# A change to a kernel

A Trainium2 kernel in raw Bass. Each change is traced through the code before it is run; then its result is given, and at the end why.

## The inputs

From the reference program:

~~~python
kernel_name = 'mk_hybrid_d1_jaxref_r8_3c020f'
~~~

The reference program's inputs, by name, type and shape:

~~~text
L0_attn_a_hidden_states: float32 [4, 512, 128]
L0_attn_a_rms1_w: float32 [128]
L0_attn_a_rms2_w: float32 [128]
L0_attn_a_in_proj_w: float32 [128, 512]
L0_attn_a_conv_w: float32 [256, 1, 4]
L0_attn_a_conv_b: float32 [256]
L0_attn_a_x_proj_w: float32 [256, 96]
L0_attn_a_dt_proj_w: float32 [64, 256]
L0_attn_a_dt_proj_b: float32 [256]
L0_attn_a_A_log: float32 [256, 16]
L0_attn_a_D_skip: float32 [256]
L0_attn_a_out_proj_w: float32 [256, 128]
L0_attn_a_router_w: float32 [128, 8]
L0_attn_a_Wg: float32 [8, 128, 512]
L0_attn_a_Wu: float32 [8, 128, 512]
L0_attn_a_Wd: float32 [8, 512, 128]
L0_attn_b_W_dq: float32 [64, 128]
L0_attn_b_W_uq: float32 [128, 64]
L0_attn_b_W_dkv: float32 [64, 128]
L0_attn_b_W_uk: float32 [128, 64]
L0_attn_b_W_uv: float32 [128, 64]
L0_attn_b_W_o: float32 [128, 128]
L0_ffn_w_gate: int32 [384, 128]
L0_ffn_w_up: int32 [384, 128]
L0_ffn_w_down: int32 [128, 384]
~~~

## The kernel

This version passes the check below. Parts that the changes do not touch are left out, as marked.

~~~python
from contextlib import ExitStack
import concourse.bass as bass
from concourse import mybir
F32 = mybir.dt.float32
BF16 = mybir.dt.bfloat16
F32R = mybir.dt.float32r
I32 = mybir.dt.int32
U32 = mybir.dt.uint32
ALU = mybir.AluOpType
ACT = mybir.ActivationFunctionType
AX = mybir.AxisListType.X
P = 128
EPS = 1e-5
NEG = -1.0e38
class Chain:
    def __init__(self, eng, sem):
        self.eng, self.sem, self.n = eng, sem, 0
    def link(self, ins):
        self.n += 1
        ins.then_inc(self.sem, 1)
        self.eng.wait_ge(self.sem, self.n)
def build(nc, x_in, rms1_w, rms2_w, in_proj_w, conv_w, conv_b, x_proj_w, dt_proj_w, dt_proj_b,
          A_log, D_skip, out_proj_w, router_w, Wg, Wu, Wd, W_dq, W_uq, W_dkv, W_uk, W_uv, W_o,
          w_gate, w_up, w_down, out):
    NB, L, D = x_in.shape
    NT = NB * L // P
    TB = L // P
# ... lines 28 to 37 left out
    NH, HS = 16, D // 16
# ... lines 39 to 47 left out
    with ctx:
        def sb(name, shape, dt=F32):
            return ctx.enter_context(nc.sbuf_tensor(name, shape, dt))
        def sem(name):
            return ctx.enter_context(nc.semaphore(name))
        ps = ctx.enter_context(nc.psum_tensor("ps", [P, 8, 512], F32))
        def bank(k, n=1):
            return ps[:, k, :] if n == 1 else ps[:, k:k + n, :]
# ... lines 56 to 180 left out
        SL = 3
        onesr = carve([L], BF16)
        zeror = carve([L], BF16)
# ... lines 184 to 190 left out
        qp = carve([2, 3, L], BF16)
        qr = carve([2, L])
        xA = carve([L])
        rs = carve([TB, NH])
        yn = carve([TB, D])
        assert at[0] <= 11 * 1024 - SPARE
        at[0] = 11 * 1024 - SPARE
        kz = carve([SL, 2, NH // 2, L], BF16)
        vv = carve([NB, TB, NH, 32])
        fsg = carve([2, L])
        assert at[0] <= HIDDEN_AT
        at[0] = HIDDEN_AT
        fhh = carve([2, HT, L])
        assert at[0] == LATE_AT
        pt = carve([2, 4, L])
        ot = carve([4, L])
# ... lines 207 to 212 stand in the diff
        yb = carve([YR, D])
        assert at[0] <= rows_at
        at[0] = rows_at
        xg0 = carve([NBLK, NROW])
        at[0] = rows_at + (2 * 3 * L) // 2 + 2 * L + L
        xg1 = carve([NBLK, NROW])
        sg = carve([2, FF])
        hs = carve([2, FF])
        wst = carve([2, 2, FF])
        gt = carve([2, TB, 2, D])
        assert at[0] <= 11 * 1024 - SPARE + 2 * (2 * (NH // 2) * L) // 2
        xg = (xg0, xg1)
        gtl = ot[:, :, :].rearrange("p u l -> p (u l)").rearrange("p (b j k d) -> p b j k d", b=2, j=TB, k=2)
# ... lines 226 to 229 left out
        def kslot(b):
            return (SL - 1 - b) % SL
# ... lines 232 to 264 left out
        s_kz = sem("key_rows_cleared")
# ... lines 266 to 303 left out
        s_u2 = sem("up_done")
# ... lines 305 to 311 left out
        s_cb = sem("expert_outputs_added")
        s_dst = sem("block_targets_ready")
        s_xr = sem("residual_added")
        s_fn = sem("ffn_normalised")
        s_ft = sem("ffn_transposed")
        s_fxT = sem("ffn_xT_ready")
        s_fg = sem("ffn_gate_done")
        s_fu = sem("ffn_up_done")
        s_fs = sem("ffn_silu_done")
        s_fh = sem("ffn_hidden_ready")
        s_fd = sem("ffn_down_done")
        s_fa = sem("ffn_added")
        s_an = sem("attn_normalised")
        s_at = sem("attn_transposed")
        s_axT = sem("attn_xT_ready")
        s_aq = sem("attn_qk_done")
        s_av = sem("attn_v_done")
        s_qh = sem("first_part_ready")
        s_qr = sem("rest_ready")
        s_qp = sem("parts_ready")
        s_qk = [[sem(f"{w}_rows_placed{b}") for w in "qk"] for b in range(NB)]
        s_qz = [sem(f"q_zeros_placed{b}") for b in range(NB)]
        s_vv = sem("v_ready")
        s_s1 = sem("scores_q_major")
        s_mx = sem("row_max_ready")
        s_m3 = sem("max_parts_ready")
        s_mt = sem("max_transposed")
        s_mr = sem("max_rows_ready")
        s_mp = [[sem(f"max_rows_placed{b}_{q}") for q in range(2)] for b in range(NB)]
        s_s2 = sem("scores_k_major")
        s_ex = sem("exp_done")
        s_pv = sem("pv_done")
        s_ot = sem("o_copied")
        s_ott = sem("o_transposed")
        s_yn = sem("attn_divided")
        s_ya = sem("attn_added")
        block = ctx.enter_context(nc.Block())
        def wait(eng, s, n):
            if not isinstance(n, int) or n > 0:
                eng.wait_ge(s, n)
        def tiles(b):
            return slice(TB * b, TB * b + TB)
        max_rows = bank(7).bitcast(BF16)[0:6 * (NH // 4), 0:L]
        def ffn_input(p, b):
            return (xT[:, 0, :], xT[:, 1, :], xE[:, 0:L], xT[:, 0, :])[b] if p else h2T[:, b, :]
        def o_bank(b, qt):
            return 6 if b == NB - 1 and qt % 2 else 7
        def tiles_of(h):
            return slice(2 * TB * h, 2 * TB * h + 2 * TB)
        def state_of(b, n):
            return b * NS + n
        ON_POOL, POOL_LAG, SUM_LAG = ((1, 3, 6, 8, 11, 13), (1, 3, 6, 8, 11, 13), (5, 10), (1, 3, 6, 8, 11, 13)), 2, 2
        NST = NB * NS
        on_pool = [g for g in range(NST) if g % NS in ON_POOL[g // NS]]
        on_dve = [g for g in range(NST) if g not in on_pool]
        sums = []
        for g in range(NST):
            if g - SUM_LAG in on_pool:
                sums.append(g - SUM_LAG)
            if g in on_dve:
                sums.append(g)
# ... lines 373 to 386 left out
        loads.append((xpw[:, :, :], x_proj_w.rearrange("(e p) n -> p e n", p=P)))
        def turn(rows, cols=P):
            turn.n += 1
            k = [turn.n - 1 - g.start for g in PREPS if g.start < turn.n <= g.stop][0]
            return ps[0:rows, 7, k * P:k * P + cols]
# ... lines 392 to 394 left out
        for src, dst in ((0, wgT), (1, wuT), (2, None)):
            for t in range(HT):
                cs = slice(t * P, t * P + P)
                prep.append((turn(P), wflt[:, src, cs], ident[:], True,
                             wdT[:, t, :] if dst is None else dst[:, cs], 0))
        n0 = len(prep)
        prep += [(turn(QL), auq[:, 0:QL], ident[:], True, auqT[0:QL, :], 0),
                 (turn(P), ao[:, :], ident[:], True, aoT[:, :], 0),
                 (turn(P), adq[0:QL, :], auqT[0:QL, :], False, wqq[:], n0 + 1),
                 (turn(P), auqT[0:QL, :], adq[0:QL, :], False, aqqT[:, :], n0 + 1),
                 (turn(KVL), auv[:, 0:KVL], aoT[:, :], False, av[0:KVL, :], n0 + 2),
                 (turn(KVL), auk[:, 0:KVL], aqqT[:, :], False, akT[0:KVL, :], n0 + 4),
                 (turn(P), adkv[0:KVL, :], akT[0:KVL, :], False, mT[:], n0 + 6),
                 (turn(P), adkv[0:KVL, :], av[0:KVL, :], False, vx[:], n0 + 5)]
        NPREP = len(prep)
        turns = (((0, 0, 0), (0, 2, P)), ((1, 0, 0), (1, 2, P)), ((0, 1, 0), (1, 1, 2 * P)), ((0, 3, 0),), ((1, 3, 0),))
        TURNS = len(turns)
# ... lines 412 to 419 stand in the diff
                (5, 0): [("tile", 3, 1), ("f_add", 2)], (5, 1): [("tile", 3, 2), ("f_down", 3), ("f_add", 3)]}
        steps, later, use = [], [], []
        for a in range(NB * PAIRS + HP + LAG):
            b, j = divmod(a, PAIRS)
            for n in range(1, NB):
                if a == max(0, PAIRS * n - 10):
                    later += [("norm", n), None, ("normalise", n), ("turn", n), ("qk", n, 0), ("qk", n, 1), ("vals", n)]
            turn_n = 0
            for i in range(2):
                c = 2 * (a - HP - LAG) + i
                unit = 0 <= c < NB * UNITS
                for part in PATTERN[i]:
                    if part == "maxima":
                        if b < NB:
                            steps.append(("maxima", b, j, turn_n))
                        turn_n += 1
                    elif part in (0, 1):
# ... lines 437 to 444 stand in the diff
                                if o < NB - 1:
                                    later += [("f_norm", 1, o), ("f_normalise", 1, o), ("f_turn", 1, o)]
                    elif part == "use":
                        steps += use
                        use = []
                    elif later:
                        short = later.pop(0)
                        if short:
                            steps.append(short)
                            if short[0] in uses:
                                use = [(uses[short[0]],) + short[1:]]
                steps += ramp.get((a, i), [])
# ... lines 457 to 463 stand in the diff
                  6: [("rank",)], 7: [("slots",)], 8: [("add_r", 0)], 9: [("add_r", 1)], 10: [("add_r", 2)],
                  11: [("add_r", 3), ("prep", 0)], 12: [("prep", 1)], 13: [("prep", 2)], 14: [("prep", 3)],
                  15: [("prep", 4)], 16: [("prep", 5)],
                  1: [("h2turn", 0), ("targets", 0)], 22: [("targets", 1)],
                  27: [("combine", 0), ("f_norm", 0, 0)], 28: [("f_normalise", 0, 0)], 29: [("f_turn", 0, 0)],
                  30: [("combine", 1), ("f_norm", 0, 1)], 31: [("f_normalise", 0, 1)], 33: [("f_turn", 0, 1)],
# ... lines 470 to 476 stand in the diff
            items.append(("block", i))
            if i in tile_after:
                items.append(("tile",) + tile_after[i])
        NITEM = len(items)
        before = [("o_turn", last, 0), ("o_turn", last, 1)] + later
        in_ffn = {(0, 0): [("o_add", last, 0), ("o_turn", last, 2), ("o_add", last, 1)],
                   (0, 1): [("o_turn", last, 3), ("o_add", last, 2)], (0, 2): [("o_add", last, 3), ("f_norm", 1, 3)],
                  (1, 0): [("f_normalise", 1, 3)], (1, 1): [("f_turn", 1, 3)]}
        last_ffn = before + [event for events in in_ffn.values() for event in events]
        LOAD_1, X_FROM = 15, 7
        def item(*what):
            return items.index(what)
        def tile_number(p, b, f):
            return (p * NB + b - 2) * HT + f
        assert PREPS[-1].stop == NPREP
        def attend(parts, events):
            for name, *args in events:
                if name in parts:
                    parts[name](*args)
        @block.sync
        def _(sp):
            for b in range(NB):
                sp.dma_start(x[:, tiles(b), :], xd[b]).then_inc(s_x[b], 16)
            sp.wait_ge(s_w, 16 * len(loads))
# ... lines 501 to 506 left out
            ):
                sp.dma_start(dst, src).then_inc(s_aw, 16)
            sp.dma_start(wde[:, :, :].rearrange("p e (t d) -> p e t d", t=FT),
                         Wd.rearrange("e (t p) d -> p e t d", p=P)).then_inc(s_wd, 16)
            sp.wait_ge(s_zr, 1)
            for h in range(2):
                sp.dma_start(moe_rows[h].rearrange("(p q) d -> p q d", p=P),
                             blank).then_inc(s_zf, 16)
            sp.wait_ge(s_cv, NB)
            sp.wait_ge(s_cd, NB)
            sp.wait_ge(s_dtp, CT * NB)
            sp.dma_start(wgu[:, :, 0, :], Wg.rearrange("e p f -> p e f")).then_inc(s_wg, 16)
            sp.dma_start(wgu[:, :, 1, :], Wu.rearrange("e p f -> p e f")).then_inc(s_wu, 16)
            def load_blocks(h):
                sp.wait_ge(s_op, NB)
                sp.wait_ge(s_sc[h], 16 * 2 * TH)
                for q in range(len(CH) - 1):
                    sp.dma_start(xg[h][:, CH[q]:CH[q + 1], :],
                                 moe_rows[h][CH[q] * P:CH[q + 1] * P, :].rearrange("(b p) d -> p b d", p=P)
                                 ).then_inc(s_xg[h][q], 16)
            def load_outputs(b):
                h, c = divmod(b, HB)
                for k in range(YR):
                    sp.wait_ge(s_yst[k], 16 * len([i for i in range(NBLK * (h + 1)) if i % YR == k]))
                sp.dma_start(got[b], moe_out[h][2 * c * L:2 * (c + 1) * L, :].rearrange(
                    "(j p k) d -> p j k d", p=P, k=2)).then_inc(s_ga[b], 16)
            load_blocks(0)
            load_blocks(1)
            def place_ones(b):
                sp.wait_ge(s_rows, 1)
                sp.wait_ge(s_kz, b + 1)
                for r in range(2):
                    sp.dma_start(kz[64 * r + QR:64 * r + MR, kslot(b), r, :, :],
                                 onesr[0:3, :].unsqueeze(1).to_broadcast([3, PAIRS, L])).then_inc(s_ones[b], 16)
            def place_zeros(b):
                if b == 2:
                    sp.wait_ge(s_fu, tile_number(0, NB - 1, HT - 1) + 1)
                for r in range(2):
                    sp.dma_start(qq[64 * r + QR:64 * r + 64, b % SL, :, :],
                                 zeror[0:64 - QR, :].unsqueeze(1).to_broadcast([64 - QR, PAIRS, L])
# ... lines 547 to 555 stand in the diff
            def place_first(b, w):
                if b >= SL:
                    sp.wait_ge(s_s2, 2 * UNITS * (b - SL + 1))
                if w == 0 and b:
                    if b < SL:
                        place_ones(b)
                    place_zeros(b)
                sp.wait_ge(s_qh, 2 * b + w + 1)
                place(b, w, (0,))
            def place_rest(b, w):
                sp.wait_ge(s_qp, 2 * (2 * b + w) + 2)
                place(b, w, (1, 2))
            place_ones(0)
            place_zeros(0)
            load_outputs(0)
            load_outputs(1)
            parts = dict(qk=place_first, qk_rest=place_rest)
            for i in range(2 * NBLK):
                attend(parts, in_moe.get(i, []))
            load_outputs(2)
            load_outputs(3)
            attend(parts, steps)
            for b in range(NB):
                sp.wait_ge(s_fa, NB + b + 1)
                sp.dma_start(od[b], x[:, tiles(b), :]).then_inc(s_out, 16)
            sp.wait_ge(s_out, 16 * NB)
        @block.gpsimd
        def _(pool):
# ... lines 584 to 641 left out
            for h in range(HB):
                pool.wait_ge(s_dl, HB * h + 1)
                G.tensor_tensor(dx[:, :, 0:L], delta[:, :, 0:L], xc[:, :, 0:L], ALU.mult).then_inc(s_dx, 1)
                for c in range(HB):
                    cs = slice(c * L, c * L + L)
                    pool.wait_ge(s_dx, HB * h + c + 1)
                    for n in range(NS):
# ... lines 649 to 652 left out
                        wait(pool, s_scan, CT * (g - RING + 1))
                        G.tensor_tensor(dBx[:, g % RING, :, :], dx[:, :, cs],
                                        bs[:, g % BS, :].unsqueeze(1).to_broadcast([P, CT, L]),
# ... lines 656 to 660 left out
                        if p in on_pool:
# ... lines 662 to 664 left out
                            k = sums.index(p)
                            wait(pool, s_ys, k - SUMS + 1)
                            G.tensor_tensor(hC[:, k % SUMS, :, :], hst[:, p % STATES, :, :],
                                            cp[:, :].unsqueeze(1).to_broadcast([P, CT, L]),
# ... lines 669 to 673 left out
            def clear_keys(b):
                G.memset(kz[:, kslot(b), :, :, :].rearrange("p r j l -> p (r j l)").bitcast(F32), 0.0).then_inc(s_kz, 1)
            def clear_values(b):
                v1 = vv[:, b].rearrange("p t h w -> p (t h) w")
                ch.link(G.memset(v1, 0.0))
                G.memset(v1[:, :, HS:HS + 1], 1.0).then_inc(s_vpad, 1)
            pool.wait_ge(s_op, NB)
            G.memset(onesr[:, :], 1.0)
            G.memset(zeror[:, :], 0.0).then_inc(s_rows, 1)
            def norm(b):
                powers(TB * b, TB)
            def add_output(b, qt):
                pool.wait_ge(s_yn, b * TB + qt + 1)
                G.tensor_tensor(x[:, TB * b + qt, :], x[:, TB * b + qt, :], yn[:, qt, :], ALU.add).then_inc(s_ya, 1)
            def split_qk(b, w):
                n = 2 * b + w
                pool.wait_ge(s_qr, n + 1)
                if b:
                    pool.wait_ge(s_qk[b - 1][w], 16 * 14)
                G.tensor_copy(qp[:, w, 1, :], qr[:, w, :]).then_inc(s_qp, 1)
                pool.wait_ge(s_qp, 2 * n + 1)
                G.tensor_tensor(qp[:, w, 2, :], qr[:, w, :], qp[:, w, 1, :], ALU.subtract).then_inc(s_qp, 1)
            def split_max(b, q):
                k, n = b % 2, 2 * b + q
                pool.wait_ge(s_mx, (2 * b + q + 1) * HP * TURNS)
                wait(pool, s_mt, n - 3)
                js = slice(HP * q, HP * q + HP)
                src, rest = nm[:, k, :, :, js], nr[:, k, :, :, js]
                first, second, third = (m3[:, k, q, :, :, c, :] for c in range(3))
                ch.link(G.tensor_copy(first, src))
                ch.link(G.tensor_tensor(rest, src, first, ALU.subtract))
                ch.link(G.tensor_copy(second, rest))
                G.tensor_tensor(third, rest, second, ALU.subtract).then_inc(s_m3, 1)
            parts = dict(norm=norm, f_norm=lambda p, b: norm(b), qk_rest=split_qk, split_max=split_max,
                         o_add=add_output)
            for i in range(2 * NBLK):
                if i:
                    put_block(i - 1)
                if i >= X_FROM and i < X_FROM + TH:
                    for k in range(2):
                        pool.wait_ge(s_h2, HB + (i - X_FROM) // TB + 1)
                        scatter(1, i - X_FROM, k)
                if i == 18:
                    pool.wait_ge(s_wpc, NPREP)
                    clear_keys(0)
                if 20 <= i < 20 + NB - 1:
                    clear_values(i - 20)
                attend(parts, in_moe.get(i, []))
# ... lines 722 to 733 stand in the diff
            ch = Chain(act, s_ach)
            for dst, src in loads:
                act.dma_start(dst, src).then_inc(s_w, 16)
            S.preload_act_table(ACT.Exp)
            act.wait_ge(s_w, 16 * len(loads))
            S.activation(aneg[:, :, :], aneg[:, :, :], ACT.Exp).then_inc(s_aexp, 1)
            def mamba_input(h, c, k):
                act.wait_ge(s_tr, HB * h + c + 1)
                S.activation(mamba_in(h, c), bank(k), ACT.Copy, scale=w1c[:, 0:1]).then_inc(s_xT, 1)
            for c in range(HB):
                mamba_input(0, c, c)
            def moe_input(b):
                act.wait_ge(s_tr2, b + 1)
                S.activation(h2T[:, b, :], bank((4, 5, 7, 7)[b]), ACT.Copy, scale=w2c[:, 0:1]).then_inc(s_h2T, 1)
            def logits(h):
                act.wait_ge(s_rt, h + 1)
                S.copy(wtok[:, tiles_of(h), :],
                       ps[:, 7 * h, 0:2 * TB * NE].rearrange("p (t e) -> p t e", e=NE)).then_inc(s_rx, 1)
            def router_exp(h):
                act.wait_ge(s_rs2, h + 1)
                S.activation(wtok[:, tiles_of(h), :], wtok[:, tiles_of(h), :], ACT.Exp).then_inc(s_re, 1)
            for h in range(HB):
                if h:
                    act.wait_ge(s_op, HB * h)
                for c in range(HB):
                    b = HB * h + c
                    banks = ((2, 3, 4, 5), (6, 7, 0, 1))[c]
                    for e in range(CT):
                        act.wait_ge(s_ip, 4 * b + e + 1)
                        S.copy(xip[:, c, e, 4:4 + L], bank(banks[e])).then_inc(s_xi, 1)
                    for e in range(CT):
                        act.wait_ge(s_ip, 4 * b + 2 + e + 1)
                        S.activation(zs[:, e, c * L:c * L + L], bank(banks[2 + e]), ACT.Silu).then_inc(s_zs, 1)
                for c in range(HB):
                    b = HB * h + c
                    for e, (done, src) in enumerate(((s_cv, bank((2, 6)[c])), (s_cd, v[:, c, 1, :]))):
                        act.wait_ge(done, b + 1)
                        S.activation(xc[:, e, c * L:c * L + L], src, ACT.Silu,
# ... lines 772 to 781 left out
                for c in range(HB):
                    b = HB * h + c
                    act.wait_ge(s_pj, b + 1)
                    S.copy(dts[0:RK, c, :], ps[0:RK, (4, 0)[c], :]).then_inc(s_dts, 1)
                S.preload_act_table_set("natural_log_exp_and_others")
                if h:
                    router_exp(h - 1)
                for c in range(HB):
                    b = HB * h + c
                    act.wait_ge(s_v, b + 1)
                    ch.link(S.activation(u[:, c, :, :], u[:, c, :, :], ACT.Exp))
                    S.activation(u[:, c, :, :], u[:, c, :, :], ACT.Ln, bias=1.0).then_inc(s_u, 1)
                def copy_b(g):
                    act.wait_ge(s_bps, g + 1)
                    wait(act, s_dbx, g - BS + 1)
                    S.copy(bs[:, g % BS, :], bank(4 + g % 2)).then_inc(s_bs, 1)
                def copy_c(g):
                    act.wait_ge(s_cps, g + 1)
                    wait(act, s_hp, pool_count(g) - 1)
                    S.copy(cp[:, :], bank(2 + g % 2)).then_inc(s_cp, 1)
                def decay(g, n, c, e):
                    wait(act, s_scan, CT * (g - 1) + e + 1)
                    S.activation(bank(6 + e), delta[:, e, c * L:c * L + L], ACT.Exp,
# ... lines 805 to 812 left out
                        decay(g, n, c, 0)
                        if g + 2 < first + HB * NS:
                            copy_b(g + 2)
                        decay(g, n, c, 1)
                        if g in on_pool:
                            copy_c(g)
            def prep_copies(q):
                act.wait_ge(s_wp, PREPS[q].stop)
                for n, (src, _, _, _, dst, _) in list(enumerate(prep))[PREPS[q]]:
                    if n in (NPREP - 2, NPREP - 6):
                        S.activation(dst.rearrange("p (r d j) -> p j r d", r=2, d=HS),
                                     src.rearrange("p (j r d) -> p j r d", r=2, d=HS), ACT.Copy,
                                     scale=QS if n == NPREP - 2 else 1.0).then_inc(s_wpc, 1)
# ... lines 826 to 831 stand in the diff
                S.copy(xA[:, 0:L], bank(7)).then_inc(s_axT, 1)
            def first_part(b, w):
                act.wait_ge(s_aq, 2 * b + w + 1)
                if b:
                    act.wait_ge(s_qk[b - 1][w], 16 * 14)
                S.copy(qp[:, w, 0, :], bank(7)).then_inc(s_qh, 1)
            def vals(b):
                act.wait_ge(s_av, b + 1)
                act.wait_ge(s_vpad, b + 1)
                S.copy(vv[:, b, :, :, 0:HS], bank(7).rearrange("p (t h d) -> p t h d", t=TB, d=HS)).then_inc(s_vv, 1)
            def place_max(b, q):
                n = 2 * b + q
                act.wait_ge(s_mt, n + 1)
                if b:
                    act.wait_ge(s_mp[b - 1][q], 32)
                S.copy(mrow[0:6 * HP, q, :], max_rows).then_inc(s_mr, 1)
                act.wait_ge(s_mr, n + 1)
                for r in range(2):
                    act.dma_start(qq[64 * r + QR:64 * r + MR, b % SL, HP * q:HP * q + HP, :],
                                  mrow[3 * HP * r:3 * HP * (r + 1), q, :]).then_inc(s_mp[b][q], 16)
# ... lines 852 to 860 stand in the diff
                    b, n = c // UNITS, c // TB
                    act.wait_ge(s_pv, c + 1)
                    wait(act, s_ott, b * TB)
                    S.copy(ot[:, n % 4, :], bank(6)).then_inc(s_ot, 1)
            def f_turn(p, b):
                act.wait_ge(s_ft, p * NB + b + 1)
                S.copy(ffn_input(p, b), bank(7)).then_inc(s_fxT, 1)
            parts = dict(f_turn=f_turn, turn=turn, qk=first_part, vals=vals, place_max=place_max, scores=exps, values=outputs,
                         h2turn=lambda c: moe_input(HB + c), route=lambda: logits(1), top_a=lambda: router_exp(1), prep=prep_copies)
            def tile_silu(n):
                act.wait_ge(s_fg, n + 1)
                wait(act, s_fh, n - 1)
                S.activation(fsg[:, n % 2, :], bank(n % 2), ACT.Silu, scale=DQ).then_inc(s_fs, 1)
            def ramp_tile(b, f):
                tile_silu(tile_number(0, b, f))
                if (b, f) == (NB - 1, HT - 1):
                    S.preload_act_table(ACT.Exp)
            parts["tile"] = ramp_tile
            def block_input(i):
                act.wait_ge(s_xt, i + 1)
                if i > 1:
                    act.wait_ge(s_u2, item("block", i - 2) + 1)
                S.activation(xh[:, i % 2, :], ps[:, 5, 0:P], ACT.Copy,
                             scale=w2c[:, 0:1]).then_inc(s_xh, 1)
            def block_weights(i):
# ... lines 886 to 888 left out
                expert = S.value_load(ebt[0:1, h, k:k + 1], min_val=0, max_val=NE - 1)
# ... lines 890 to 893 left out
                if i > 1:
                    act.wait_ge(s_u2, item("block", i - 2) + 1)
                S.copy(wst[:, i % 2, :, :].rearrange("p g f -> p (g f)"),
                       wgu[:, bass.ds(expert, 1), :, :].rearrange("p o g f -> p (o g f)")).then_inc(s_ws, 1)
            block_weights(0)
            block_input(0)
            block_weights(1)
            block_input(1)
            for m, what in enumerate(items):
                act.wait_ge(s_g, m + 1)
                wait(act, s_hm, m - 1)
                S.activation(sg[:, m % 2, :], bank(m % 2), ACT.Silu,
                             scale=1.0 if what[0] == "block" else DQ).then_inc(s_sg, 1)
                if what[0] == "block":
                    i = what[1]
                    if i + 2 < 2 * NBLK:
# ... lines 910 to 915 stand in the diff
                for f in range(HT):
                    tile_silu(tile_number(1, b, f))
                    attend(parts, in_ffn.get((b, f), []))
        @block.vector
        def _(dve):
            V = nc.vector
            ch = Chain(dve, s_dch)
            count = {"var": 0}
            def moments(src, b, n=TB):
                t0 = TB * b
                for j in range(n):
                    last = V.bn_stats(stats[:, t0 + j, :], src[:, t0 + j, :])
                ch.link(last)
# ... lines 929 to 969 left out
            V.tensor_copy(sel[:, :, :], selr[:, :].unsqueeze(2).to_broadcast([P, 2 * NS, P]))
# ... lines 971 to 976 left out
            def top_a(h):
# ... lines 978 to 980 left out
                V.tensor_tensor(wtok[:, sl, :], wtok[:, sl, :], m8[:, sl].unsqueeze(2).to_broadcast([P, TH, NE]),
                                ALU.subtract).then_inc(s_rs2, 1)
            def top_b(h):
                sl = tiles_of(h)
                dve.wait_ge(s_re, h + 1)
                wait(dve, s_rk, h)
                ch.link(V.tensor_reduce(m8[:, sl], wtok[:, sl, :], AX, ALU.add))
                ch.link(V.reciprocal(m8[:, sl], m8[:, sl]))
                ch.link(V.tensor_tensor(wtok[:, sl, :], wtok[:, sl, :], m8[:, sl].unsqueeze(2).to_broadcast([P, TH, NE]),
# ... lines 990 to 997 left out
                io = iota8[:, :].unsqueeze(1).to_broadcast([P, TH, NE])
                for k in range(2):
                    last = V.tensor_tensor(req[:, k], io, ridf[:, k, :].unsqueeze(2).to_broadcast([P, TH, NE]),
# ... lines 1001 to 1003 left out
            def find_slots(h, ranks):
                dve.wait_ge(s_rk, h + 1)
                tot = ranks[:, TH, :]
                ch.link(V.tensor_tensor(scmp[:, 0:NE, :], tot.unsqueeze(2).to_broadcast([P, NE, NE]),
                                        iota_p[:, :].unsqueeze(1).to_broadcast([P, NE, NE]), ALU.is_gt))
                ch.link(V.tensor_reduce(nblk[:, :], scmp[:, 0:NE, :], AX, ALU.add))
                ch.link(V.tensor_tensor_scan(incl[:, :], ones8[:, :], nblk[:, :], 0.0, ALU.mult, ALU.add))
                V.tensor_tensor(scmp[:, :, :], incl[:, :].unsqueeze(1).to_broadcast([P, NBLK, NE]),
                                iota_b[:, :].unsqueeze(2).to_broadcast([P, NBLK, NE]), ALU.is_le)
# ... lines 1013 to 1015 left out
                ch.link(V.scalar_tensor_tensor(slots[:, :, :], excl[:, :].unsqueeze(1).to_broadcast([P, TH, NE]), float(P),
# ... lines 1017 to 1023 left out
            def rank_bank(h):
                return ps[:, (1, 7)[h], 0:(TH + 1) * NE].rearrange("p (t e) -> p t e", e=NE)
            input_norm(1)
            for h in range(HB):
# ... lines 1028 to 1038 left out
                for c in range(HB):
# ... lines 1040 to 1042 left out
                    src = ps[rows, (4, 0)[c], :]
# ... lines 1044 to 1079 left out
                def weigh(g):
                    if g in on_pool:
                        return
                    k = sums.index(g)
                    dve.wait_ge(s_cps, g + 1)
                    dve.wait_ge(s_scan, CT * g + CT)
                    wait(dve, s_ys, k - SUMS + 1)
                    V.tensor_tensor(hC[:, k % SUMS, :, :], hst[:, g % STATES, :, :],
                                    bank(2 + g % 2).unsqueeze(1).to_broadcast([P, CT, L]), ALU.mult).then_inc(s_hc, 1)
# ... lines 1089 to 1132 left out
            def add_r(b):
                V.tensor_tensor(x[:, tiles(b), :], x[:, tiles(b), :], r[:, tiles(b), :], ALU.add).then_inc(s_xr, 1)
            def combine(b):
                h, c = divmod(b, HB)
                dve.wait_ge(s_ga[b], 16)
                dve.wait_ge(s_xr, b + 1)
                for k in range(2):
# ... lines 1140 to 1143 left out
                    if k:
                        last.then_inc(s_cb, 1)
                        dve.wait_ge(s_cb, b + 1)
# ... lines 1147 to 1176 left out
            def rest_part(b, w):
                dve.wait_ge(s_qh, 2 * b + w + 1)
                wait(dve, s_qp, 2 * (2 * b + w - 2) + 2)
                V.tensor_tensor(qr[:, w, :], bank(7), qp[:, w, 0, :], ALU.subtract).then_inc(s_qr, 1)
            def maxima(b, j, n):
                m = (b * PAIRS + j) * TURNS + n
# ... lines 1183 to 1185 left out
                wait(dve, s_mx, m - 1)
                for r, qt, col in turns[n]:
                    w = (qt + 1) * P
                    last = V.tensor_tensor_reduce(out=junk[:, m % 2, col:col + w], in0=ps[:, 4 + m % 2, col:col + w],
# ... lines 1190 to 1193 left out
            def finish(b, qt):
# ... lines 1195 to 1199 left out
                wait(dve, s_ya, n - TB)
                V.tensor_tensor(yn[:, qt, :].rearrange("p (h d) -> p h d", d=HS), o[:, :, 0:HS],
                                rs[:, qt, :].unsqueeze(2).to_broadcast([P, NH, HS]), ALU.mult).then_inc(s_yn, 1)
            parts = dict(norm=norm, normalise=normalise_block, f_norm=f_norm, f_normalise=f_normalise, qk_rest=rest_part,
                         maxima=maxima, o_add=finish, h2norm=lambda: h2_norm(1, asked_h2), top_a=lambda: top_a(1),
                         top_b=lambda: top_b(1), slots=lambda: find_slots(1, rank_bank(1)), add_r=add_r, combine=combine,
                         targets=targets)
            def block_out(i):
                dve.wait_ge(s_dn, i + 1)
                wait(dve, s_yst[i % YR], 16 * (i // YR))
                V.tensor_copy(yb[:, i % YR, :], ps[:, 6, 0:D]).then_inc(s_yb, 1)
            def hid(p, b, f):
# ... lines 1212 to 1214 left out
                if f == 0:
                    wait(dve, s_fd, p * NB + b - 1)
# ... lines 1217 to 1224 left out
            parts.update(f_add=lambda b: add(0, b), tile=lambda b, f: hid(0, b, f))
            for m, what in enumerate(items):
                dve.wait_ge(s_sg, m + 1)
                dve.wait_ge(s_u2, m + 1)
                if what[0] == "block":
                    i = what[1]
                    wait(dve, s_dn, i - 1)
# ... lines 1232 to 1234 left out
                    attend(parts, in_moe.get(i, []))
                else:
                    b, f = what[1:]
                    wait(dve, s_fd, b)
                    V.tensor_tensor(fh0[:, f, :], sg[:, m % 2, :], bank(2 + m % 2), ALU.mult).then_inc(s_hm, 1)
            block_out(2 * NBLK - 1)
            attend(parts, steps)
            attend(parts, before)
            for b in range(NB):
                for f in range(HT):
# ... lines 1245 to 1247 left out
                    attend(parts, in_ffn.get((b, f), []))
            add(1, NB - 1)
        @block.tensor
        def _(pe):
# ... lines 1252 to 1255 left out
            def turn_input(h, c, k):
                pe.wait_ge(s_nb, HB * h + c + 1)
                for j in range(TB):
                    last = T.transpose(ps[:, k, j * P:j * P + P], nb[:, c, j, :], ident[:])
# ... lines 1260 to 1262 left out
            def prepare(q):
                pe.wait_ge(s_wflt, 1)
                pe.wait_ge(s_aw, 16 * 9)
                wait(pe, s_wpc, PREPS[q].start)
# ... lines 1267 to 1269 left out
            def turn_h2(b):
                pe.wait_ge(s_h2, b + 1)
                for j in range(TB):
                    last = T.transpose(ps[:, (4, 5, 7, 7)[b], j * P:j * P + P], nb[:, b % HB, j, :], ident[:])
                last.then_inc(s_tr2, 1)
            def router(h):
                pe.wait_ge(s_h2T, HB * h + HB)
                for c in range(HB):
                    for j in range(TB):
                        t = c * TB + j
                        last = mm(ps[:, 7 * h, t * NE:t * NE + NE], h2T[:, HB * h + c, j * P:j * P + P], rw[:])
                last.then_inc(s_rt, 1)
            def rank(h):
                pe.wait_ge(s_mk, h + 1)
                o = ps[:, (1, 7)[h], 0:(TH + 1) * NE]
# ... lines 1285 to 1291 left out
            for h in range(HB):
# ... lines 1293 to 1319 left out
                for c in range(HB):
# ... lines 1321 to 1325 left out
                    for e in range(CT):
                        last = mm(ps[0:RK + 2 * NS, (4, 0)[c], :], xpw[:, e, :], xc[:, e, c * L:c * L + L],
# ... lines 1328 to 1338 left out
                def spread_b(g):
                    n, c = g % NS, g // NS % HB
                    wait(pe, s_bs, g - 1)
                    mm(bank(4 + g % 2), row(n), bc3[0:96, c * L:c * L + L]).then_inc(s_bps, 1)
                def spread_c(g):
# ... lines 1344 to 1346 left out
                    else:
                        wait(pe, s_hc, dve_count(g - 2))
# ... lines 1349 to 1352 left out
                def ysum(g):
# ... lines 1354 to 1357 left out
                    src = hC[:, sums.index(g) % SUMS, :, :]
# ... lines 1359 to 1374 left out
                wait(pe, s_sl, h)
# ... lines 1376 to 1388 left out
                for c in range(HB):
                    for j in range(TB):
                        for e in range(CT):
                            last = mm(ps[:, 4 + 2 * h + c, j * P:j * P + P], zs[:, e, c * L + j * P:c * L + j * P + P],
                                      opw[:, e, :], start=(e == 0), stop=(e == CT - 1))
                    last.then_inc(s_op, 1)
            def turn_last(c):
                pe.wait_ge(s_r, NB)
                wait(pe, s_h2T, HB + c)
# ... lines 1398 to 1401 left out
            def block_turn(i):
# ... lines 1403 to 1406 left out
                wait(pe, s_xh, i)
                T.transpose(ps[:, 5, 0:P], xg[h][:, k, 0:D], ident[:]).then_inc(s_xt, 1)
            def gate_up(i):
# ... lines 1410 to 1412 left out
                wait(pe, s_sg, m - 1)
                for f in range(FT):
                    fs = slice(f * P, f * P + P)
                    last = mm(ps[:, m % 2, fs], wst[:, i % 2, 0, fs], xh[:, i % 2, :])
                last.then_inc(s_g, 1)
                wait(pe, s_hm, m - 1)
                for f in range(FT):
                    fs = slice(f * P, f * P + P)
                    last = mm(ps[:, 2 + m % 2, fs], wst[:, i % 2, 1, fs], xh[:, i % 2, :])
                last.then_inc(s_u2, 1)
            def down(i, e):
                pe.wait_ge(s_hm, item("block", i) + 1)
                wait(pe, s_yb, i)
                for f in range(FT):
                    last = mm(ps[:, 6, 0:D], hs[:, i % 2, f * P:f * P + P],
# ... lines 1428 to 1435 left out
            def turn(b):
                pe.wait_ge(s_an, b + 1)
                bank7((s_axT,), (b + 1,))
                for j in range(TB):
                    last = T.transpose(ps[:, 7, j * P:j * P + P], nb[:, b % 2, j, :], ident[:])
                last.then_inc(s_at, 1)
            def qk(b, w):
                bank7((s_qh, s_qr), (2 * b + w + 1,) * 2)
                pe.wait_ge(s_axT, b + 1)
                mm(bank(7), (wqq, mT)[w][:], xA[:, 0:L]).then_inc(s_aq, 1)
            def vals(b):
                bank7((s_vv,), (b + 1,))
                for j in range(TB):
                    last = mm(ps[:, 7, j * P:j * P + P], xA[:, j * P:j * P + P], vx[:])
                last.then_inc(s_av, 1)
            def maxima(b, j, n):
                if j == n == 0:
                    for w in range(2):
                        pe.wait_ge(s_qk[b][w], 16 * 14)
                    pe.wait_ge(s_qz[b], 32)
                    if b < SL:
                        pe.wait_ge(s_ones[b], 32)
                m = (b * PAIRS + j) * TURNS + n
                wait(pe, s_mx, m - 1)
                for r, qt, col in turns[n]:
                    w = (qt + 1) * P
                    last = mm(ps[:, 4 + m % 2, col:col + w], qq[:, b % SL, j, qt * P:qt * P + P],
                              kz[:, kslot(b), r, j, 0:w])
                last.then_inc(s_s1, 1)
            def place_max(b, q):
                n = 2 * b + q
                pe.wait_ge(s_m3, n + 1)
                bank7((s_mr,), (n + 1,))
                for qt in range(TB):
                    last = T.transpose(max_rows[:, qt * P:qt * P + P],
                                       m3[:, b % 2, q, qt, :, :, :].rearrange("p r c j -> p (r c j)"), identb[:])
                last.then_inc(s_mt, 1)
            def scores(c, q):
                b, u, kt = c // UNITS, c // TB % 4, c % TB
                if c == q == 0:
                    pe.wait_ge(s_fh, tile_number(0, NB - 1, HT - 1) + 1)
                if c % (UNITS // 2) == 0 and q == 0:
                    pe.wait_ge(s_mp[b][u // 2], 32)
                wait(pe, s_ex, 2 * (c - 1) + q + 1)
                for r in range(2):
                    mm(ps[:, 2 * q + r, kt * P:L], kz[:, kslot(b), r, 2 * u + q, kt * P:kt * P + P],
                       qq[:, b % SL, 2 * u + q, kt * P:L], stop=False)
                for r in range(2):
                    last = mm(ps[:, 2 * q + r, kt * P:kt * P + P], identb[:], kmask[:], start=False)
                last.then_inc(s_s2, 1)
            def values(c):
                b, u, kt = c // UNITS, c // TB % 4, c % TB
                pe.wait_ge(s_ex, 2 * c + 2)
                if c == 0:
                    pe.wait_ge(s_fa, NB)
                if kt == 0:
# ... lines 1492 to 1498 stand in the diff
                if o_bank(b, qt) == 7:
                    bank7((s_yn,), (b * TB + qt + 1,))
                elif qt > 1:
                    pe.wait_ge(s_yn, b * TB + qt - 1)
                for u in range(4):
                    last = T.transpose(ps[:, o_bank(b, qt), u * P:u * P + P], ot[:, u, qt * P:qt * P + P], ident[:])
                last.then_inc(s_ott, 1)
            def f_turn(p, b):
                pe.wait_ge(s_fn, p * NB + b + 1)
                bank7((s_fxT,), (p * NB + b + 1,))
                for j in range(TB):
                    last = T.transpose(ps[:, 7, j * P:j * P + P], nb[:, b % 2, j, :], ident[:])
                last.then_inc(s_ft, 1)
            parts = dict(f_turn=f_turn, turn=turn, qk=qk, vals=vals, maxima=maxima, place_max=place_max, scores=scores,
                         values=values, o_turn=finish, h2turn=turn_last, route=lambda: router(1), rank=rank_last, prep=prepare)
# ... lines 1514 to 1517 left out
            def moe_tile(b, f):
                m = item("tile", b, f)
                pe.wait_ge(s_fxT, b + 1)
                wait(pe, s_sg, m - 1)
                mm(bank(m % 2), wgT[:, f * P:f * P + P], ffn_input(0, b)).then_inc(s_g, 1)
                wait(pe, s_hm, m - 1)
                mm(bank(2 + m % 2), wuT[:, f * P:f * P + P], ffn_input(0, b)).then_inc(s_u2, 1)
            def ffn_tile(p, b, f):
                n = tile_number(p, b, f)
                pe.wait_ge(s_fxT, p * NB + b + 1)
                wait(pe, s_fh, n - 1)
                mm(bank(n % 2), wgT[:, f * P:f * P + P], ffn_input(p, b)).then_inc(s_fg, 1)
                mm(bank(2 + n % 2), wuT[:, f * P:f * P + P], ffn_input(p, b)).then_inc(s_fu, 1)
            def ffn_down(p, b):
# ... lines 1532 to 1536 left out
                else:
                    pe.wait_ge(s_fh, tile_number(p, b, HT - 1) + 1)
                    wait(pe, s_fa, q - 1 if p else b)
# ... lines 1540 to 1542 left out
                for t in range(TB):
                    for f in range(HT):
                        last = mm(ps[:, o, t * P:t * P + P], src[:, f, t * P:t * P + P],
                                  wdT[:, f, :], start=(f == 0), stop=(f == HT - 1))
                last.then_inc(s_fd, 1)
            parts.update(f_down=lambda b: ffn_down(0, b), tile=lambda b, f: ffn_tile(0, b, f))
            expert = []
            for what in items:
# ... lines 1551 to 1557 left out
                expert.append(T.value_load(ebt[0:1, h, k:k + 1], min_val=0, max_val=NE - 1))
# ... lines 1559 to 1563 left out
                attend(parts, in_moe.get(i, []))
            down(2 * NBLK - 1, expert[-1])
            pe.wait_ge(s_hm, NITEM)
            attend(parts, steps)
            attend(parts, before)
            for b in range(NB):
                for f in range(HT):
# ... lines 1571 to 1573 left out
                    attend(parts, in_ffn.get((b, f), []))
# ... lines 1575 to 1581 left out
def kernel(**inputs):
# ... lines 1583 to 1588 left out
    for name in _INS:
        a = _np.ascontiguousarray(inputs[name])
        arrays[f"in_{name}"] = a
        args.append(nc.dram_tensor(f"in_{name}", a.shape, _mybir.dt.from_np(a.dtype), kind="ExternalInput").ap())
# ... lines 1593 to 1596 left out
~~~

## The check

Each version is built for the chip and then run in the instruction-level simulator with its race detector on. The run must end, and the outputs must be finite and agree with the reference within bounds. A version can fail by a data race, a semaphore race, a deadlock, NaN or inf, wrong values, a read of memory that it has not written, or a refusal by the build. The simulator fills memory that was never written with NaN and refuses most reads of bytes that still belong to an earlier tile. The race detector takes semaphore waits and drains, with what follows from them, as order. Queue order serves between TensorE's matmuls and transposes, except in the row-tile case below; on another engine it does not order a compute instruction's write after an earlier compute instruction's read, whatever the distance. It also counts as data races, when nothing orders them, two engines on one PSUM bank and 32-partition quadrant, reads included; two matmuls from different row tiles of one tiling mode into one bank and quadrant; and two Pool instructions in which different Q7 cores both read or both write the same 16 partitions, the cores being counted from each operand's start partition. A wait on an engine's compute instruction covers its earlier compute instructions. Most reads of SBUF or PSUM bytes last written under another tensor's name are refused, padding included.

## Change 1, to the kernel above

~~~diff
--- before.py
+++ after.py
@@ -207,6 +207,7 @@
         mrow = carve([2, L], BF16)
         xE = carve([L])
         junk = carve([2, L])
+        pts = (pt[:, 0], pt[:, 1], r[:, :, :].rearrange("p (g k) d -> p g (k d)", g=4))
         fh0 = vv[:, NB - 1].rearrange("p t h w -> p (t h w)")[:, 0:HT * L].rearrange("p (f l) -> p f l", f=HT)
         at[0] = moe_from
         xh = carve([2, P])
@@ -412,8 +413,8 @@
         PAIRS, UNITS, LAG = NH // 2, (NH // 4) * TB, 2
         HP = PAIRS // 2
         uses = {"qk": "qk_rest", "o_turn": "o_add"}
-        PATTERN = (("maxima", 0, "use", "maxima", 1, "maxima", "values", "short"),
-                   (0, "use", "maxima", 1, "maxima", "values", "short"))
+        PATTERN = (("maxima", 0, "use", "maxima", 1, "values", "maxima", "short"),
+                   (0, "use", "maxima", 1, "maxima", "short"))
         ramp = {(1, 1): [("combine", 2), ("f_norm", 0, 2)], (2, 0): [("f_normalise", 0, 2), ("f_turn", 0, 2)],
                 (2, 1): [("combine", 3), ("f_norm", 0, 3)], (3, 0): [("tile", 2, 0), ("f_normalise", 0, 3)],
                 (3, 1): [("tile", 2, 1), ("f_turn", 0, 3)], (4, 0): [("tile", 2, 2)], (4, 1): [("tile", 3, 0), ("f_down", 2)],
@@ -437,8 +438,8 @@
                         if unit:
                             steps.append(("scores", c, part))
                     elif part == "values":
-                        if 0 < c <= NB * UNITS:
-                            steps.append(("values", c - 1))
+                        if 2 <= c <= NB * UNITS:
+                            steps += [("values", c - 2), ("values", c - 1)]
                             if c % UNITS == 0:
                                 o = c // UNITS - 1
                                 later = [("o_turn", o, qt) for qt in range(TB)] + later
@@ -457,7 +458,8 @@
             if b < NB and j % HP == HP - 1:
                 steps.append(("split_max", b, j // HP))
                 later = [None, ("place_max", b, j // HP)] + later
-        steps.append(("values", NB * UNITS - 1))
+        for c in range(NB * UNITS - 2, NB * UNITS):
+            steps.append(("values", c))
         steps += use
         last = NB - 1
         in_moe = {0: [("h2norm",)], 2: [("h2turn", 1)], 3: [("route",)], 4: [("top_a",)], 5: [("top_b",)],
@@ -470,7 +472,6 @@
                   34: [("f_down", 0)], 35: [("f_add", 0), ("norm", 0)], 36: [("normalise", 0)], 37: [("turn", 0)],
                   38: [("qk", 0, 0)], 39: [("qk_rest", 0, 0)], 40: [("qk", 0, 1)], 41: [("qk_rest", 0, 1)], 42: [("vals", 0)],
                   43: [("f_down", 1)], 44: [("f_add", 1)]}
-        ramp_first = steps[:steps.index(("qk_rest", 1, 0))]
         tile_after = {30: (0, 0), 31: (0, 1), 32: (0, 2), 34: (1, 0), 35: (1, 1), 36: (1, 2)}
         items = []
         for i in range(2 * NBLK):
@@ -547,9 +548,13 @@
                                  ).then_inc(s_qz[b], 16)
             def place(b, w, parts):
                 g = kslot(b) if w else b % SL
+                sent = 0 if 0 in parts else 6
                 for n, part in enumerate(((0, 0, 1, 0, 2, 1, 1), (0, 1, 0, 2, 0, 1, 2))[w]):
                     if part in parts:
                         for r in range(2):
+                            if b:
+                                wait(sp, s_qk[b][w], 16 * (sent - 3))
+                            sent += 1
                             rows = slice(64 * r + HS * n, 64 * r + HS * n + HS)
                             sp.dma_start(kz[rows, g, r, :, :] if w else qq[rows, g, :, :],
                                          qp[64 * r:64 * r + 64, w, part, :]).then_inc(s_qk[b][w], 16)
@@ -722,12 +727,7 @@
             put_block(2 * NBLK - 1)
             pool.wait_ge(s_fd, 2)
             clear_values(NB - 1)
-            pool.wait_ge(s_u2, NITEM)
-            clear_keys(1)
-            attend(parts, ramp_first)
-            pool.wait_ge(s_cb, NB)
-            clear_keys(2)
-            attend(parts, steps[len(ramp_first):] + last_ffn)
+            attend(parts, steps + last_ffn)
         @block.scalar
         def _(act):
             S = nc.scalar
@@ -826,6 +826,14 @@
                     else:
                         S.copy(dst, src).then_inc(s_wpc, 1)
             S.preload_act_table(ACT.Silu)
+            def clear_keys(b):
+                S.copy(kz[:, kslot(b), :, :, :].rearrange("p r j l -> p (r j l)").bitcast(F32).rearrange(
+                    "p (n l) -> p n l", l=L // 2),
+                       zeror[:, :].bitcast(F32).unsqueeze(1).to_broadcast([P, 2 * PAIRS, L // 2])).then_inc(s_kz, 1)
+            def clear_last(b):
+                if b == NB - 1:
+                    act.wait_ge(s_cb, NB)
+                    clear_keys(2)
             def turn(b):
                 act.wait_ge(s_at, b + 1)
                 wait(act, s_av, b)
@@ -852,9 +860,11 @@
             def exps(c, q):
                 kt = c % TB
                 if q == 0:
-                    wait(act, s_pv, c - 1)
+                    wait(act, s_pv, c - 2)
+                    if c == 2:
+                        act.wait_ge(s_xr, NB)
                 act.wait_ge(s_s2, 2 * c + q + 1)
-                S.activation(pt[:, c % 2, 2 * q:2 * q + 2, kt * P:L], ps[:, 2 * q:2 * q + 2, kt * P:L],
+                S.activation(pts[c % 3][:, 2 * q:2 * q + 2, kt * P:L], ps[:, 2 * q:2 * q + 2, kt * P:L],
                              ACT.Exp).then_inc(s_ex, 1)
             def outputs(c):
                 if c % TB == TB - 1:
@@ -910,6 +920,10 @@
                         block_input(i + 2)
                         block_weights(i + 2)
                     attend(parts, in_moe.get(i, []))
+            parts["combine"] = clear_last
+            act.wait_ge(s_u2, NITEM)
+            act.wait_ge(s_kz, 1)
+            clear_keys(1)
             attend(parts, steps)
             attend(parts, before)
             for b in range(NB):
@@ -1492,7 +1506,7 @@
                     wait(pe, s_ot, c // TB)
                 for g in range(4):
                     last = mm(ps[32 * g:32 * g + 32, 6, kt * P:L], vv[:, b, kt, 4 * u + g, :],
-                              pt[:, c % 2, g, kt * P:L], start=(kt == 0), stop=(kt == TB - 1))
+                              pts[c % 3][:, g, kt * P:L], start=(kt == 0), stop=(kt == TB - 1))
                 last.then_inc(s_pv, 1)
             def finish(b, qt):
                 pe.wait_ge(s_ot, 4 * (b + 1))
~~~

### Trace

1. The hunks, in order:
   - `pts` adds a third exp buffer, a view of `r` as [P, 4, 512].
   - `PATTERN` moves and pairs `values`.
   - `values` emits c-2 and c-1 together, with a two-entry tail.
   - `ramp_first` goes.
   - `place` gains `wait(sp, s_qk[b][w], 16 * (sent - 3))` between its DMAs.
   - Pool loses `clear_keys(1)` and `clear_keys(2)` with their waits on `s_u2` and `s_cb`.
   - ACT gains a `clear_keys` that copies from `zeror`, plus `clear_last`.
   - `exps` waits `s_pv` at c-2, waits `s_xr`, and writes `pts[c % 3]`. PE `values` reads `pts[c % 3]`.

2. Third buffer, shape and owner. NB = 4, L = 512, P = 128, TB = 4 and NT = 16. `r` split as g=4, k=4, d=128 gives [P, 4, 512], the shape of `pt[:, 0]`. The bytes are written under `r` by the exp and read under `r` by the matmul. For kt = 1, columns 128:512 are written and the same columns are read, so no unwritten byte is touched. The dtype of `r` is in a left-out line; it is added to `x` as an ordinary operand.

3. Can the first exp into `r` meet an old reader? c = 2 is the first use. `act.wait_ge(s_xr, NB)` waits for the fourth `add_r`, which also covers earlier Vector reads of `r`. The four `add_r` events sit at blocks 8 to 11, long before. This closes on the `s_xr` line.

4. Does slot reuse hold? exps(c) overwrites the slot of c-3. values(c-3) brings `s_pv` to c-2, exactly the value waited. For c = 3 that is `s_pv` >= 1, after values(0). For c = 63 it is 61, after values(60).

5. Values schedule. a runs 0..37, c = 2(a-6)+i, so c reaches 63. `values` now stands only in the i = 0 pattern, at even c: c = 2 emits 0, 1; c = 16 emits 14, 15; c = 62 emits 60, 61. The tail emits 62, 63. Every value is issued once. The maxima count is 3 + 2 = 5 = `TURNS`.

6. Deadlock in the pairing? PE at c = 2 issues scores(2,0), scores(2,1), values(0), values(1), then scores(3,0), which waits for exps(2,0). exps(2,0) needs no `s_pv`. exps(3,0) needs values(0), already issued. At c = 20, outputs(19) waits `s_ott` >= 4; the four short places at c = 16..19 hold o_turn(0,0..3), and the place_max insertion comes after a = 15. values(20), kt = 0, waits `s_ot` for unit 4 and is issued at c = 22, after outputs(19) on ACT. No cycle appears.

7. ACT `clear_keys` operands. Each `kz` slot is 2·8·512 bf16 = 4096 fp32 words, viewed as 16 x 256. `zeror` as fp32 is 256 words, broadcast to 16. Both are SBUF and legal for ACT. Pool writes `zeror` before its `clear_keys(0)`, so `act.wait_ge(s_kz, 1)` covers the read. It also orders the two engines' increments: Pool makes 1, ACT makes 2 and 3. `place_ones(b)` waits b+1. That semaphore is sound.

8. Does `clear_keys(2)` wait for enough? It writes slot 0. `act.wait_ge(s_cb, NB)` covers DVE through combine(3), which follows `block_out(2 * NBLK - 1)` and hence the last down. `parts["combine"]` is set after the MoE loop, so blocks 27 and 30 do not call it. It closes.

9. Does `clear_keys(1)`, slot 1, wait for enough? Its Pool form followed `put_block(2 * NBLK - 1)`; the ACT form has `s_kz` at 1 and `s_u2` at NITEM. After that increment DVE still reads the last `sg` and writes the last `hs`, and PE reads `hs` in down. The final carve assert permits `sg`, `hs` and `gt` to reach into slots 0 and 1. `rows_at`, SPARE, NBLK and NROW are left out, so whether `hs` really reaches slot 1 cannot be formed. It remains a possible data race.

10. The new waits in `place`, for b = 1, w = 0. Part 0 occurs three times, giving six DMAs; parts 1 and 2 give eight, so the total is 14 and `sent` runs 0..5, then 6..13. The wait is skipped for `sent` 0..3. At `sent` = 4 it is `s_qk[1][0]` >= 16. Four DMAs on that semaphore are then issued and nothing has waited on any of them, so up to 64 may arrive. At `sent` = 13 the wait is 160 with 13 DMAs issued, up to 208.

11. Can only one set of increments meet the value 16? The Trainium skill's DMA page says that completion is not FIFO per issuing engine, and that two DMAs in flight on one semaphore let a wait pass on the later one's increments. So 16 can come from the first, second, third or fourth DMA, or a mixture. Nothing reads data on the strength of this wait, so no value suffers; but the wait itself is met by different increments, which the check counts as a semaphore race.

12. Do other printed waits have this form? `s_qk` elsewhere is waited at 16·14, the full total. `s_w` is waited at the count of all loads, and `s_sc` at 16·2·TH. `s_x`, `s_ga`, `s_mp` and `s_yst` are split per batch, half or slot. The partial wait is of a new kind among the printed lines. b = 0 skips it; b = 1 meets it at the fifth DMA.

13. Hang from the throttle? Each waited count is below the DMAs already issued, so it is always reached.

14. Weighing. The three-slot buffer, the paired values and the `s_kz` handover close. Two faults remain: the `clear_keys(1)` overlap, possible but resting on left-out sizes, and the partial waits on a shared DMA semaphore, which stand in printed lines on every schedule. The forecast is a semaphore race at `place` for b = 1. The remaining doubt is whether the detector takes DMAs of one queue as ordered.

Verdict before the run: it fails with a semaphore race (chance of passing: 36 in 100).

### Result

The version failed with a semaphore race.

~~~text
SemaphoreRace: SP (I-159) waits for semaphore $223 q_rows_placed1 >= 16, which can be met by SP (I-154) (incremented it to 16) and also by SP (I-157) (incremented it to 64): on hardware the wait may pass after either.
~~~

## Trying a fix

Steps 10 and 11 found this: `q_rows_placed1` is `s_qk[1][0]`, and the wait for 16 at `sent` = 4 follows four outstanding DMAs, I-154 taking the count to 16 and I-157 to 64. The repair must count every DMA already issued whenever it waits.

~~~diff
--- before.py
+++ after.py
@@ -553,6 +553,6 @@
                     if part in parts:
                         for r in range(2):
-                            if b:
-                                wait(sp, s_qk[b][w], 16 * (sent - 3))
+                            if b and sent % 4 == 0:
+                                wait(sp, s_qk[b][w], 16 * sent)
                             sent += 1
                             rows = slice(64 * r + HS * n, 64 * r + HS * n + HS)
~~~

Waits now stand at `sent` = 4, 8 and 12 for 64, 128 and 192, each the full total issued; later increments follow the wait. At most four DMAs stay outstanding per semaphore. Step 9's doubt shrinks: `sg` matches a bank, so FF = 512, and `wst` plus `gt` fill 4096 words, keeping `hs` below slot 1. Hidden faults in the third buffer or left-out users of `gt` remain the risk. Chance of passing: 79 in 100.

The patched version passed the check.

The run confirms that full-total waits remove the reported race; the patched version was not run on a chip. The patch cures the fault and keeps a throttle, but gives up the sliding window: the fifth DMA now waits for all four before it. "At most four DMAs stay outstanding per semaphore" holds for b > 0; `if b` leaves all 14 of b = 0 unthrottled. The try's "must count every DMA already issued" is too strict for repairs in general: it holds for these waits on one shared semaphore, while a separate semaphore for each place in the window would keep the sliding window at the cost of more semaphores.

## Why change 1 failed

An increment that a semaphore wait for at least a count does not count, but that could help to meet it in place of one that it counts, must be ordered after the wait or after the increments that the wait counts. At the fifth DMA the other three increments are ordered after neither. The message reports this, and the Trainium skill's DMA page gives the ground: completion is not FIFO per issuing engine. Before the change `place` had no wait between its DMAs, and every printed reader of `s_qk` waited for the full 16·14.

On a chip the failing wait would only throttle issue. Readers and overwriters of the rows still wait for the full total in `maxima`, `first_part` and `split_qk`, so an early pass harms no data by the printed code. The failing version was not run on a chip.

The trace in hindsight. The forecast was right. Steps 10 and 11 hold and decided it. The result settles step 14's doubt: the detector does not take DMAs of one SP queue as completing in order. Step 9 is false where it says that whether `hs` reaches slot 1 cannot be formed: slot 1 ends at the bound of the final carve assert and holds 4096 words, and `wst` and `gt`, carved after `hs`, take 4096 words. So `hs` ends at or below the start of slot 1, and the overlap of `hs` that step 14 still counts as a fault is ruled out. The users of `gt` in left-out lines stayed open. The patched version keeps that `clear_keys(1)` and its waits unchanged, so the check finds no race there.

To carry over. When a change adds a wait between DMAs that share one semaphore, compare the waited value with everything already issued on it; a value below that total can be met by different DMAs, even when the wait only throttles issue, unless the DMAs beyond the value are ordered after those that it counts.
